# A change to a kernel

A Trainium2 kernel in raw Bass. Each change is traced through the code before it is run; then its result is given, and at the end why.

## The inputs

The reference program's inputs, by name, type and shape:

~~~text
x: float32 [8, 256, 320]
ctx_768: float32 [8, 77, 192]
L0_xattn_Wq: float32 [320, 320]
L0_xattn_Wk: float32 [192, 320]
L0_xattn_Wv: float32 [192, 320]
L0_xattn_Wq_ca: float32 [4, 320]
L0_xattn_Wk_ca: float32 [192, 320]
L0_xattn_Wv_ca: float32 [192, 320]
L0_xattn_Wout: float32 [320, 320]
L0_xattn_b_out: float32 [320]
L1_xattn_Wq: float32 [320, 320]
L1_xattn_Wk: float32 [192, 320]
L1_xattn_Wv: float32 [192, 320]
L1_xattn_Wo: float32 [320, 320]
L1_xattn_bo: float32 [320]
~~~

## The kernel

This version passes the check below. Parts that the changes do not touch are left out, as marked.

~~~python
import concourse.bass as bass
from concourse import mybir
from contextlib import ExitStack
import numpy as np
B, SQ, H = 8, 256, 320
CTX, CAD, T = 77, 192, 4
QT = SQ // 128
CK = CAD // 2
XG = [112, 112, 96]
HEADS0, D0, KEYS0 = 8, 40, CTX - T
HG0 = [3, 3, 2]
G0 = [h * D0 for h in HG0]
HEADS1, D1, KEYS1 = 20, 16, CTX
HG1 = [7, 7, 6]
# ... lines 15 to 21 stand in the diff
HT = HEADS0 * T
SCALE0, SCALE1 = float(D0) ** -0.5, float(D1) ** -0.5
JOBS_A, JOBS_B = 32, 24
# ... lines 25 to 31 stand in the diff
        k = 0
        while k < keys:
            tile, row = divmod(h * keys + k, 128)
            n = min(keys - k, 128 - row)
            out.append((h, k, n, tile, row))
            k += n
# ... lines 38 to 43 stand in the diff
    out = []
    for tile, (o, n) in enumerate(VT):
# ... lines 46 to 50 left out
def v_loads(hg, keys, tiles):
    full = [n * keys // 128 for n in hg]
    rest = [n * keys % 128 for n in hg]
    out = [(128, g, 1, 0, full[g]) for g in range(3) if full[g] > 1] or [(128, 0, 3, 0, 1)]
# ... lines 55 to 61 stand in the diff
    c = {}
    c["ident"] = np.eye(128)
    head0 = np.zeros((128, 3))
    head1 = np.zeros((128, 7))
    head8 = np.zeros((128, 3, HEADS0))
# ... lines 67 to 70 left out
    for g in range(3):
        for r in range(G0[g]):
            head8[r, g, HO0[g] + r // D0] = 1
    head96 = np.zeros((128, HEADS0))
# ... lines 75 to 92 stand in the diff
        expand[ch % 96, ch // 96, q] = 1
# ... lines 94 to 96 left out
def xattn_kernel(nc, t):
# ... lines 98 to 100 left out
    with es:
        def sb(name, shape, dt=f32):
            return es.enter_context(nc.sbuf_tensor(name, shape, dt))
        def sem(name):
            return es.enter_context(nc.semaphore(name))
        small = sb("small", [128, sum(SMALL.values())])
# ... lines 107 to 113 stand in the diff
        wq1, bias0, bias1 = (wide[:, :, a:a + n] for a, n in zip(o, WIDE.values()))
        whi = sb("whi", [112, 3, sum(SPLIT.values())], f32r)
# ... lines 116 to 137 left out
        q1hi = sb("q1hi", [119, 3, SQ], f32r)
# ... lines 139 to 141 left out
        k1hi = sb("k1hi", [119, T1 * 128], f32r)
        k1lo = sb("k1lo", [112, T1 * 128], f32r)
# ... lines 144 to 170 stand in the diff
        mx2 = sb("mx2", [96, 2 * HEADS0])
        sh2 = sb("sh2", [96, 2 * HEADS0, T])
        e2 = sb("e2", [96, 2 * HEADS0, T])
        sum2 = sb("sum2", [96, 2 * HEADS0])
        rc2 = sb("rc2", [96, 2 * HEADS0])
        p2 = sb("p2", [96, 2 * HEADS0, T])
        x1 = sb("x1", [112, 3, SQ])
        x1res = sb("x1res", [112, 3, SQ])
        def inside(buf, at=0):
            flat = buf if len(buf.shape) == 2 else buf[:, :, :].rearrange("p a n -> p (a n)")
            return flat[0:CK, at:at + 2 * H].rearrange("p (j n) -> p j n", j=2)
        p1flat = p1[:, :, :].rearrange("p a q -> p (a q)")
        kt1flat = kt1lo[:, :, :, :].rearrange("p g b k -> p (g b k)")
        wk0, wv0, wkca, wvca = inside(kt1flat), inside(kt1flat, 2 * H), inside(x1), inside(x1res)
# ... lines 185 to 192 stand in the diff
        v2w = p1flat[:, 4 * SQ:4 * SQ + 2 * H].rearrange("p (a n) -> p a n", a=2)
        bank = [es.enter_context(nc.psum_tensor(f"bank{i}", [128, 512], f32)) for i in range(8)]
        def dram(name, shape, dt=f32):
            return nc.dram_tensor(name, shape, dt, kind="Internal").ap()
        sel_d = [dram("sel0_scratch", (HEADS0, T0 * 128)), dram("sel1_scratch", (7, T1 * 128))]
        v0_d = dram("v0_scratch", (B, HEADS0, KEYS0, D0))
        v1_d = dram("v1_scratch", (B, HEADS1, KEYS1, D1))
        wk2_d = dram("wk2_scratch", (B, 128, PAIRS, HT))
# ... lines 201 to 207 stand in the diff
        full_b = [sem(f"bank_b{i}_full") for i in range(4)]
        free_b = [sem(f"bank_b{i}_drained") for i in range(4)]
        kv0_in, kv1_in, kvca_in, wq0t_in = (sem(n) for n in ("kv0_weights_loaded", "kv1_weights_loaded", "kvca_weights_loaded", "wq0t_loaded"))
        wsplit_in, ca_in, small_in, wide_in, wo0_in, expand_in, vones_in = (
            sem(n) for n in ("split_weights_loaded", "ca_loaded", "small_loaded", "wide_loaded", "wo0_loaded", "expand_loaded", "value_ones_loaded"))
        sel_copied = sem("sel_copied")
        sel_ready = sem("sel_loaded")
        ones_stored = sem("missing_heads_ones_stored")
        setup_full = sem("setup_bank_full")
        setup_copied, setup_k_split, k_hi_step = sem("setup_bank_copied"), sem("setup_k_split"), sem("setup_k_hi")
        init_dve = sem("dve_buffers_initialised")
# ... lines 219 to 225 stand in the diff
        v2w_stored, wk2_stored = sem("v2w_stored"), sem("wk2_stored")
        xt_in, xres_in, xkeys_in, v2w_in, v0c_in, v1c_in = (
            sem(n) for n in ("xt_loaded", "xres_loaded", "xkeys_loaded", "v2w_loaded", "v0c_loaded", "v1c_loaded"))
        q0hi_ready, q0hi2_ready, q1hi_ready = sem("q0hi_ready"), sem("q0hi2_ready"), sem("q1hi_ready")
        mt0_placed, mt1_placed = sem("mt0_placed"), sem("mt1_placed")
        g_hi = sem("g_hi_written")
# ... lines 232 to 243 stand in the diff
        def at(b, n, k):
            return b * n + k
        def wait(eng, s, b, n, k):
            v = at(b, n, k)
            if not isinstance(v, int) or v > 0:
                eng.wait_ge(s, v)
# ... lines 250 to 255 left out
        def a_drained(eng, b, *jobs):
# ... lines 257 to 266 stand in the diff
        def b_free(pe, b, j):
            if not isinstance(b, int) or uses_b(b, j) > 0:
                pe.wait_ge(free_b[j % 4], uses_b(b, j))
        def b_full(eng, b, j):
            eng.wait_ge(full_b[j % 4], uses_b(b, j) + 1)
        def bank_a(j):
            return bank[j % 4]
        def bank_b(j):
            return bank[4 + j % 4]
# ... lines 276 to 299 left out
        def _(sp):
# ... lines 301 to 307 left out
            def load_v2w(b):
# ... lines 309 to 317 stand in the diff
                rows_of = src[b].rearrange("h k d -> (h k) d")
                for rows, g, groups, tile, tiles in loads:
# ... lines 320 to 340 left out
            for w, name, done in ((wkca, "wkca", kvca_in), (wvca, "wvca", kvca_in), (wk1, "wk1", kv1_in), (wv1, "wv1", kv1_in)):
                sp.dma_start(w, t[name].rearrange("(j p) n -> p j n", p=CK)).then_inc(done, 16)
# ... lines 343 to 351 stand in the diff
            sp.dma_start(k0hi[120:128, :].bitcast(f32), sel_d[0]).then_inc(sel_ready, 16)
# ... lines 353 to 355 left out
            def store_v(stage, dst, keys, first_job, done):
                for tile, row, n, b, k in v_pieces(keys):
                    setup_drained(sp, first_job + tile)
                    sp.dma_start(dst[b, :, k:k + n, :].rearrange("h k d -> k h d"),
                                 stage[row:row + n, tile, :].rearrange("k (h d) -> k h d", d=dst.shape[3])).then_inc(done, 16)
# ... lines 361 to 367 stand in the diff
                        wait(sp, xtlo_ready, b, 1, 1)
                        load_xt(b + 1)
                if do_a:
# ... lines 371 to 373 left out
                    sp.dma_start(q0hi[120:128, :, :].bitcast(f32), mt0[:, :].bitcast(f32).unsqueeze(1).to_broadcast([HEADS0, 3, SQ])).then_inc(mt0_placed, 16)
# ... lines 375 to 395 stand in the diff
                        sp.dma_start(denc_d[odd], uc[64 * odd + D0:64 * odd + D0 + 1, :, :]).then_inc(denc_st, 16)
                    wait(sp, denc_st, b, 32, 32)
                    sp.dma_start(denc[:, :], denc_d.rearrange("o p c -> (o p c)").rearrange("(r n) -> r n", r=128)).then_inc(denc_in, 16)
                    a_drained(sp, b, A_U + 2)
                    sp.dma_start(den0_d[:, 0:2, :], u0[120:123, 0:2, :]).then_inc(den0_st, 16)
                    sp.dma_start(den0_d[0:HG0[2], 2, :], u0[G0[2]:G0[2] + HG0[2], 2, :]).then_inc(den0_st, 16)
# ... lines 402 to 406 left out
                    for odd in range(2):
                        sp.dma_start(rbc[64 * odd:64 * odd + D0, :, :],
                                     rc_d[odd].unsqueeze(0).to_broadcast([D0, PAIRS, CAD])).then_inc(rbc_in, 16)
                if do_a:
                    if isinstance(b, int) and b == 0:
                        setup_drained(sp, S_WK2 + 1)
# ... lines 413 to 425 stand in the diff
                        load_v(0, b + 1)
                if do_c:
                    b_drained(sp, b - 1, B_O + 1)
# ... lines 429 to 450 left out
        def _(pe):
            mm, tr = nc.tensor.matmul, nc.tensor.transpose
# ... lines 453 to 456 left out
            def setup_k(w, keys, rows, offs, job):
                for g, half in HALVES:
                    ps = setup_free_bank(job)
# ... lines 460 to 481 left out
            def setup_ca_products():
# ... lines 483 to 493 left out
                for half in range(2):
                    ps = setup_free_bank(S_V2W + half)
# ... lines 496 to 504 left out
            def body(b, do_a, do_b, do_c, more_a):
# ... lines 506 to 519 left out
                def products(out, w, cols, hi, lo):
                    last = None
                    for k in range(3):
                        r = XG[k]
                        for n, (wpart, part) in enumerate(((w[0], hi), (w[0], lo), (w[1], hi))):
                            last = mm(out, wpart[0:r, k, cols], part[0:r, k, :], start=k == n == 0, stop=k == n == 2)
# ... lines 526 to 544 stand in the diff
                        wait(pe, k1_ready, b - 1, 1, 1)
                    for i in range(first, last_):
# ... lines 547 to 579 left out
                if do_a:
# ... lines 581 to 588 left out
                    for i in range(3):
                        a_free(pe, b, A_SM + i)
                        for q, g in (((i, 0), (i, 1)) if i < 2 else ((0, 2), (1, 2))):
                            cols = (HG0[g] * KEYS0 + 1) // 2 * 2
                            c = (220 * g) if i < 2 else 146 * q
                            last = mm(bank_a(A_SM + i)[:, c:c + cols], q0hi[0:120, g, q * 128:(q + 1) * 128],
# ... lines 595 to 601 stand in the diff
                    a_free(pe, b, A_M)
# ... lines 603 to 610 stand in the diff
                    setup_k(wk1, KEYS1, XG, XO, S_K1)
                def layer0_scores(i):
# ... lines 613 to 618 left out
                    for e in range(2):
                        tile = 2 * i + e
                        g = TILE_GROUP0[tile][0]
                        ps = bank_a(A_ST + i)[:, e * SQ:(e + 1) * SQ]
                        keys = slice(tile * 128, (tile + 1) * 128)
# ... lines 624 to 642 left out
                if do_a:
                    wait(pe, mtc_placed, b, 16, 16)
                    for c in range(3):
                        for k in range(QT):
                            job = A_CT + 2 * c + k
                            a_free(pe, b, job)
                            mm(bank_a(job)[:, :], gst[:, k * 128:(k + 1) * 128], cast[:, c * 512:(c + 1) * 512], start=True, stop=True)\
# ... lines 650 to 660 stand in the diff
                        a_drained(pe, b, *(range(A_CT, A_CT + 4), range(A_CT + 4, A_CT + 6))[i])
                        a_free(pe, b, A_CU + i)
                        for e in range(2):
                            for k in range(QT):
                                for odd in range(2):
                                    h = 4 * i + 2 * e + odd
# ... lines 667 to 672 stand in the diff
                        a_drained(pe, b, A_ST + g)
                        a_free(pe, b, A_U + g)
                        rows = G0[g] + HG0[g]
# ... lines 676 to 679 left out
                if isinstance(b, int) and b == 0:
                    setup_ca_products()
# ... lines 682 to 688 stand in the diff
                            tile = 2 * i + e
                            g = TILE_GROUP1[tile][0]
                            ps = bank_b(B_ST + i)[:, e * SQ:(e + 1) * SQ]
                            keys, r = slice(tile * 128, (tile + 1) * 128), XG[g]
                            mm(ps, k1hi[:, keys], q1hi[:, g, :], start=True, stop=False)
                            mm(ps, k1hi[0:r, keys], q1lo[0:r, g, :], start=False, stop=False)
                            last = mm(ps, k1lo[0:r, keys], q1hi[0:r, g, :], start=False, stop=True)
                        last.then_inc(full_b[(B_ST + i) % 4], 1)
# ... lines 697 to 705 stand in the diff
                    a_free(pe, b, A_S2)
                    for p in range(PAIRS):
# ... lines 708 to 738 left out
        def _(act):
            def copy(out, in_):
                return nc.scalar.activation(out, in_, ACT.Copy)
# ... lines 742 to 750 left out
            copy(whi[:, :, :].rearrange("p g n -> p (g n)"), w_whole).then_inc(whi_ready, 1)
# ... lines 752 to 763 stand in the diff
                if do_a:
                    a_full(act, b, A_Q01)
                    copy(q0hi[0:120, 0:2, :], bank_a(A_Q01)[0:120, :].rearrange("p (g q) -> p g q", q=SQ)).then_inc(q0hi_ready, 1)
# ... lines 767 to 770 left out
                if isinstance(b, int) and b == 1:
                    act.wait_ge(wk2_stored, 16 * PAIRS)
                    act.wait_ge(v2w_stored, 16)
                    act.wait_ge(v1_stored, 16 * len(v_pieces(KEYS1)))
                if do_b:
                    for i in range(2):
                        b_full(act, b - 1, B_Q + i)
# ... lines 778 to 785 stand in the diff
                        nc.scalar.activation(p0[:, 2 * i:2 * i + 2, :].rearrange("p a q -> p (a q)"), bank_a(A_ST + i)[:, :], ACT.Exp, scale=SCALE0)\
# ... lines 787 to 793 left out
                if do_a:
                    wait(act, hsc_ready, b, 1, 0)
                    for i in range(2):
# ... lines 797 to 802 stand in the diff
                        rows = G0[g] + HG0[g]
                        copy(u0[0:rows, g, :], bank_a(A_U + g)[0:rows, 0:SQ]).then_inc(free_a[(A_U + g) % 4], 1)
# ... lines 805 to 814 stand in the diff
                        setup_copy(S_WK2 + half, (wk2[:, 2 * half:2 * half + 2, :].rearrange("p a n -> p (a n)"), setup_bank(S_WK2 + half)[:, :]))
# ... lines 816 to 818 left out
                if do_b:
                    for i in range(T1 // 2):
# ... lines 821 to 828 stand in the diff
                    a_drained(act, b, A_TR)
# ... lines 830 to 832 left out
        def _(dve):
            tt, cp = nc.vector.tensor_tensor, nc.vector.tensor_copy
# ... lines 835 to 841 stand in the diff
            nc.vector.memset(rbc[:, :, :].rearrange("p a c -> p (a c)"), 1.0)
# ... lines 843 to 846 left out
            nc.vector.memset(xkeys[:, :, :, D0:D0 + 1].rearrange("p k h d -> p (k h) d"), 1.0).then_inc(init_dve, 1)
            def split_k(hi, lo, keys, rows, first, done):
                for i, (g, half) in enumerate(HALVES):
# ... lines 850 to 852 left out
                    ps = setup_bank(first + i)[0:rows[g], 0:4 * keys]
# ... lines 854 to 875 left out
            def body(b, do_a, do_b, do_c, more_a):
# ... lines 877 to 912 left out
                if do_a:
                    for i in range(3):
                        a_full(dve, b, A_SM + i)
                        if i < 2:
                            dst = negm0[:, i, 0:6].rearrange("p (g h) -> p g h", g=2)
                            src = bank_a(A_SM + i)[:, 0:440].rearrange("p (g k) -> p g k", g=2)[:, :, 0:219]\
                                .rearrange("p g (h k) -> p g h k", k=KEYS0)
                        else:
                            dst = negm0[:, :, 6:8]
                            src = bank_a(A_SM + i)[:, 0:292].rearrange("p (q h k) -> p q h k", q=2, k=KEYS0)
# ... lines 923 to 930 left out
                if do_a:
                    a_full(dve, b, A_M)
                    cp(mtc[:, :], bank_a(A_M)[0:NC, SQ:SQ + 128]).then_inc(mtc_ready, 1)
                    cp(mt0[0:HEADS0, :], bank_a(A_M)[0:HEADS0, 0:SQ]).then_inc(free_a[A_M % 4], 1)
                if isinstance(b, int) and b == 0:
                    mask_kv2()
                    split_k(kt1hi, kt1lo, KEYS1, XG, S_K1, 6)
                if do_b:
# ... lines 939 to 959 stand in the diff
                if do_a:
                    wait(dve, den0_in, b, 16, 16)
                    nc.vector.reciprocal(rec0[:, :], den0[:, :]).then_inc(rec0_ready, 1)
                    wait(dve, rbc_in, b, 32, 32)
                    tt(hsc[:, :, :], uc[:, :, :], rbc[:, :, :], ALU.mult).then_inc(hsc_ready, 1)
# ... lines 965 to 1001 left out
        def _(pool):
# ... lines 1003 to 1007 left out
            def build_cast(b):
                nc.gpsimd.tensor_tensor(cast[0:96, :].rearrange("p (h c) -> p h c", c=CAD),
# ... lines 1010 to 1027 stand in the diff
                    (kt1hi, kt1lo, head1, k1hi, k1lo, HG1, XG, TO1, KEYS1, k1_ready))[layer]
# ... lines 1029 to 1036 left out
            def split_x(b):
                wait(pool, xthi_ready, b, 1, 1)
                nc.gpsimd.tensor_tensor(xtlo[:, :, :], xt[:, :, :], xthi[:, :, :].bitcast(f32), ALU.subtract).then_inc(xtlo_ready, 1)
            split_x(0)
            pool.wait_ge(ca_split, 2)
            build_cast(0)
# ... lines 1043 to 1049 stand in the diff
                        pool.wait_ge(vones_in, 32)
                        setup_drained(pool, S_K1 + 5)
# ... lines 1052 to 1067 stand in the diff
                        b_drained(pool, b - 1, B_O, B_O + 1)
# ... lines 1069 to 1077 left out
def kernel(**inputs):
# ... lines 1079 to 1083 left out
    wq0t = np.zeros((H, PAIRS, 2, 64), np.float32)
# ... lines 1085 to 1088 left out
    def groups(w, sizes, rows):
# ... lines 1090 to 1117 left out
~~~

## The check

Each version is built for the chip and then run in the instruction-level simulator with its race detector on. The run must end, and the outputs must be finite and agree with the reference within bounds. A version can fail by a data race, a semaphore race, a deadlock, NaN or inf, wrong values, a read of memory that it has not written, or a refusal by the build. The simulator fills memory that was never written with NaN and refuses most reads of bytes that still belong to an earlier tile.

## Change 1, to the kernel above

~~~diff
--- before.py
+++ after.py
@@ -15,7 +15,8 @@
 TILES0 = [2, 2, 2]
 TILES1 = [5, 5, 4]
 T0, T1 = sum(TILES0), sum(TILES1)
-V0C, V1C = 3 * D0 + 3, 7 * D1 + 7
+V0C = 3 * D0 + 3
+VD1 = D1 + 1
 CCOL = HEADS0 * CAD
 NC = CCOL // 128
 PAIRS = HEADS0 // 2
@@ -25,7 +26,8 @@
 USES_A, USES_B = JOBS_A // 4, JOBS_B // 4
 A_Q01, A_Q2G, A_CS, A_SM, A_M, A_ST, A_CT, A_CU, A_U, A_S2, A_TR, A_EX, A_O = (
     0, 1, 2, 8, 11, 12, 15, 21, 23, 26, 27, 28, 29)
-B_Q, B_SM, B_M, B_ST, B_O, B_U = 0, 2, 10, 12, 19, 21
+B_Q, B_U, B_SM, B_M, B_T, B_ST, B_O = 0, 2, 4, 12, 13, 15, 22
+LATE_B = (B_U, B_U + 1, B_T, B_T + 1, B_O, B_O + 1)
 def pieces(heads, keys):
     out = []
     for h in range(heads):
@@ -38,6 +40,9 @@
     return out
 def offsets(sizes):
     return [sum(sizes[:i]) for i in range(len(sizes))]
+TILE_HEADS1 = [(7 * g + 128 * a // KEYS1, (min(128 * a + 128, HG1[g] * KEYS1) - 1) // KEYS1 - 128 * a // KEYS1 + 1)
+               for g in range(3) for a in range(TILES1[g])]
+HT1 = max(n for _, n in TILE_HEADS1)
 TO0, TO1, HO0, HO1, GO0, XO = (offsets(s) for s in (TILES0, TILES1, HG0, HG1, G0, XG))
 VT = [(o, min(128, B * CTX - o)) for o in range(0, B * CTX, 128)]
 def v_pieces(keys):
@@ -55,7 +60,7 @@
     return out + [(rest[0], 0, 2, full[0], 1), (rest[2], 2, 1, full[2], 1)]
 LOADS0, LOADS1 = v_loads(HG0, KEYS0, TILES0), v_loads(HG1, KEYS1, TILES1)
 N_V0, N_V1 = 16 * len(LOADS0), 16 * len(LOADS1)
-SMALL = {"ident": 128, "head0": 3, "head1": 7, "head8": 3 * HEADS0, "head96": HEADS0, "vhead0": T0 * 3, "vhead1": T1 * 7}
+SMALL = {"ident": 128, "head0": 3, "head1": 7, "head8": 3 * HEADS0, "head96": HEADS0, "vhead0": T0 * 3, "vhead1": T1 * HT1}
 WIDE = {"wq1": H, "b0": 1, "b1": 1}
 SPLIT = {"wq0": H, "wca": 3 * HT, "wo1": H}
 def constants():
@@ -75,18 +80,23 @@
     for i in range(3 * HT):
         head96[i, i % HT // T] = 1
     c["head0"], c["head1"], c["head8"], c["head96"] = head0, head1, head8.reshape(128, -1), head96
-    for name, hg, to, ho, keys, tiles, cols, d in (("0", HG0, TO0, HO0, KEYS0, T0, V0C, D0), ("1", HG1, TO1, HO1, KEYS1, T1, V1C, D1)):
-        sel = np.zeros((HEADS0 if name == "0" else hg[0], tiles, 128))
-        v = np.zeros((128, tiles, cols))
+    for name, hg, to, ho, keys, tiles, d in (("0", HG0, TO0, HO0, KEYS0, T0, D0), ("1", HG1, TO1, HO1, KEYS1, T1, D1)):
+        layer0 = name == "0"
+        sel = np.zeros((HEADS0 if layer0 else hg[0], tiles, 128))
+        v = np.zeros((128, tiles, V0C)) if layer0 else np.zeros((128, tiles, HT1, VD1))
+        mask = np.zeros((128, tiles, hg[0] if layer0 else HT1))
         for g in range(3):
             for h, _, n, tile, row in pieces(hg[g], keys):
-                sel[h + (ho[g] if name == "0" else 0), to[g] + tile, row:row + n] = 1
-                v[row:row + n, to[g] + tile, hg[g] * d + h] = 1
+                a = to[g] + tile
+                sel[h + (ho[g] if layer0 else 0), a, row:row + n] = 1
+                if layer0:
+                    v[row:row + n, a, hg[g] * d + h] = 1
+                    mask[row:row + n, a, h] = 1
+                else:
+                    in_tile = ho[g] + h - TILE_HEADS1[a][0]
+                    v[row:row + n, a, in_tile, d] = 1
+                    mask[row:row + n, a, in_tile] = 1
         c["sel" + name], c["vone" + name] = sel.reshape(len(sel), -1), v.reshape(128, -1)
-        mask = np.zeros((128, tiles, hg[0]))
-        for g in range(3):
-            for h, _, n, tile, row in pieces(hg[g], keys):
-                mask[row:row + n, to[g] + tile, h] = 1
         c["vhead" + name] = mask.reshape(128, -1)
     expand = np.zeros((96, 2, SQ))
     for q, ch in enumerate(np.linspace(0, CAD - 1, SQ).astype(np.int64)):
@@ -107,7 +117,7 @@
         o = offsets(list(SMALL.values()))
         ident, head0, head1, head8, head96, vhead0, vhead1 = (small[:, a:a + n] for a, n in zip(o, SMALL.values()))
         head8 = head8.rearrange("p (g h) -> p g h", g=3)
-        vhead0, vhead1 = vhead0.rearrange("p (a h) -> p a h", h=3), vhead1.rearrange("p (a h) -> p a h", h=7)
+        vhead0, vhead1 = vhead0.rearrange("p (a h) -> p a h", h=3), vhead1.rearrange("p (a h) -> p a h", h=HT1)
         expand = sb("expand", [96, 2, SQ])
         wide = sb("wide", [112, 3, sum(WIDE.values())])
         o = offsets(list(WIDE.values()))
@@ -144,27 +154,28 @@
         v0c = sb("v0c", [128, T0, D0])
         v1c = sb("v1c", [128, T1, D1])
         v0 = sb("v0", [128, T0, V0C])
-        v1 = sb("v1", [128, T1, V1C])
+        v1 = sb("v1", [128, T1, HT1, VD1])
+        zeros = sb("zeros", [1, HEADS1 * VD1], f32r)
         negm0 = sb("negm0", [128, QT, HEADS0])
-        negm1 = sb("negm1", [128, QT, 21])
+        negm1 = sb("negm1", [128, QT, HEADS1])
         negmc = sb("negmc", [128, NC])
         mt0 = sb("mt0", [HEADS0, SQ], f32r)
-        mt1 = sb("mt1", [7, 3, SQ], f32r)
+        mt1 = sb("mt1", [HEADS1, SQ], f32r)
         mtc = sb("mtc", [NC, 128], f32r)
         p0 = sb("p0", [128, T0, SQ])
         p1 = sb("p1", [128, T1, SQ])
         pc = sb("pc", [128, QT, CCOL])
         u0 = sb("u0", [V0C, 3, SQ])
-        u1 = sb("u1", [120, 3, SQ])
+        heads1 = sb("heads1", [128, QT, 384])
         uc = sb("uc", [128, PAIRS, CAD])
         den0, rec0 = (sb(n, [128, 3 * HG0[0] * QT]) for n in ("den0", "rec0"))
-        den1, rec1 = (sb(n, [128, 3 * HG1[0] * QT]) for n in ("den1", "rec1"))
+        rec1 = sb("rec1", [128, QT, HEADS1])
         denc, recc = sb("denc", [128, CCOL // 128]), sb("recc", [128, CCOL // 128])
         rb = sb("rb", [120, 3, SQ])
         rbc = sb("rbc", [128, PAIRS, CAD])
         at0 = sb("at0", [128, 3, SQ])
-        at1hi = sb("at1hi", [112, 3, SQ], f32r)
-        at1lo = sb("at1lo", [112, 3, SQ], f32r)
+        at1 = sb("at1", [120, 2, 3, SQ], f32r)
+        at1hi, at1lo = (at1[0:112, i, :, :] for i in range(2))
         hsc = sb("hsc", [128, PAIRS, CAD])
         wk2b = sb("wk2b", [128, PAIRS, HT])
         s2t = sb("s2t", [HT, CAD])
@@ -185,8 +196,8 @@
         split_cols = 3 * sum(SPLIT.values())
         w_whole = p1flat[0:112, 0:split_cols]
         wk1, wv1 = inside(p1flat, split_cols), inside(p1flat, split_cols + 2 * H)
-        wq0t = v1[0:120, :, :].rearrange("p a c -> p (a c)")[:, 0:3 * PAIRS * 128].rearrange("p (g n) -> p g n", g=3)
-        k2bd, v2bd = rb, u1
+        wq0t = at1[:, :, :, :].bitcast(f32).rearrange("p i g q -> p (i g q)").rearrange("p (g n) -> p g n", g=3)
+        k2bd, v2bd = rb, heads1[:, :, :].rearrange("p q n -> p (q n)").rearrange("p (g n) -> p g n", g=3)
         ca_whole = p0[0:3 * HT, :, :].rearrange("p a q -> p (a q)")
         vstage = pc[:, :, :].rearrange("p a n -> p (a n)")[:, 0:5 * H].rearrange("p (a n) -> p a n", a=5)
         wk2 = p1[:, 0:4, :]
@@ -201,7 +212,6 @@
         v2w_d = dram("v2w_scratch", (B, HT, H))
         mtc_d = dram("mtc_scratch", (NC, 128))
         den0_d, r0_d = (dram(n, (HG0[0], 3, SQ)) for n in ("den0_scratch", "rec0_scratch"))
-        den1_d, r1_d = (dram(n, (HG1[0], 3, SQ)) for n in ("den1_scratch", "rec1_scratch"))
         denc_d, rc_d = dram("denc_scratch", (2, PAIRS, CAD)), dram("recc_scratch", (2, PAIRS, CAD))
         full_a = [sem(f"bank_a{i}_full") for i in range(4)]
         free_a = [sem(f"bank_a{i}_drained") for i in range(4)]
@@ -219,7 +229,7 @@
         init_pool = sem("pool_buffers_initialised")
         ca_split, whi_ready, wlo_ready = sem("ca_split"), sem("weights_high_ready"), sem("weights_low_ready")
         xthi_ready, xtlo_ready = sem("xthi_ready"), sem("xtlo_ready")
-        at1_whole, at1hi_ready = sem("at1_whole"), sem("at1hi_ready")
+        heads1_ready, at1hi_ready = sem("heads1_normalised"), sem("at1hi_ready")
         v0_stored, v1_stored = sem("v0_stored"), sem("v1_stored")
         kv2_masked = sem("k2_v2_masked")
         dve_init_step = sem("dve_init_step")
@@ -232,12 +242,12 @@
         k0_ready, k1_ready = (sem(n) for n in ("k0_ready", "k1_ready"))
         v0_ready, v1_ready, cast_ready = sem("v0_ready"), sem("v1_ready"), sem("cast_ready")
         mtc_ready, mtc_st, mtc_placed = sem("mtc_ready"), sem("mtc_stored"), sem("mtc_placed")
-        den0_st, den1_st, denc_st = sem("den0_stored"), sem("den1_stored"), sem("denc_stored")
-        den0_in, den1_in, denc_in = (sem(n) for n in ("den0_gathered", "den1_gathered", "denc_gathered"))
+        den0_st, denc_st = sem("den0_stored"), sem("denc_stored")
+        den0_in, denc_in = (sem(n) for n in ("den0_gathered", "denc_gathered"))
         rec0_ready, rec1_ready, recc_ready = (sem(n) for n in ("rec0_ready", "rec1_ready", "recc_ready"))
-        rec0_st, rec1_st, recc_st = (sem(n) for n in ("rec0_stored", "rec1_stored", "recc_stored"))
-        rb0_in, rb1_in, rbc_in = (sem(n) for n in ("rb0_spread", "rb1_spread", "rbc_spread"))
-        at0_ready, at1_ready, hsc_ready = (sem(n) for n in ("at0_ready", "at1_ready", "hsc_ready"))
+        rec0_st, recc_st = (sem(n) for n in ("rec0_stored", "recc_stored"))
+        rb0_in, rbc_in = (sem(n) for n in ("rb0_spread", "rbc_spread"))
+        at0_ready, hsc_ready = (sem(n) for n in ("at0_ready", "hsc_ready"))
         wk2b_in, p2_ready = sem("wk2b_loaded"), sem("p2_ready")
         e2_ready, soft2 = sem("e2_ready"), sem("soft2_step")
         x1res_ready, out_stored = sem("x1res_ready"), sem("out_stored")
@@ -257,10 +267,12 @@
             for j in jobs:
                 wait(eng, free_a[j % 4], b, USES_A, j // 4 + 1)
         def uses_b(b, j):
-            if isinstance(b, int) and b == B:
-                return b * USES_B - 1
-            none_yet = isinstance(b, int) and b == 0 and j < B_O
-            return b * USES_B + (j // 4 - (1 if j % 4 in (B_O % 4, (B_O + 1) % 4) and not none_yet else 0))
+            first, none_left = isinstance(b, int) and b == 0, isinstance(b, int) and b == B
+            same_bank = range(j % 4, JOBS_B, 4)
+            missing = sum(1 for i in same_bank if i in LATE_B and (i < j or not first))
+            if none_left:
+                missing += sum(1 for i in same_bank if i not in LATE_B and i < j)
+            return b * USES_B + (j // 4 - missing)
         def b_drained(eng, b, *jobs):
             for j in jobs:
                 eng.wait_ge(free_b[j % 4], uses_b(b, j) + 1)
@@ -309,9 +321,6 @@
                 sp.dma_start(wo0[96:128, 2, :], v2w_d[b, :, :]).then_inc(v2w_in, 16)
             def load_wk2(b):
                 sp.dma_start(wk2b[:, :, :], wk2_d[b, :, :, :]).then_inc(wk2b_in, 16)
-            def spread(src, heads, d, done):
-                sp.dma_start(rb[0:heads * d, :, :], src.rearrange("h g q -> h (g q)").unsqueeze(1).to_broadcast([heads, d, 3 * SQ]))\
-                    .then_inc(done, 16)
             def load_v(layer, b):
                 src, dst, loads, ho, to, keys, done = (
                     (v0_d, v0c, LOADS0, HO0, TO0, KEYS0, v0c_in), (v1_d, v1c, LOADS1, HO1, TO1, KEYS1, v1c_in))[layer]
@@ -343,9 +352,9 @@
             sp.dma_start(wq0t, t["wq0t"]).then_inc(wq0t_in, 16)
             sp.dma_start(wo0[:, :, :], t["wo0"]).then_inc(wo0_in, 16)
             sp.dma_start(v0[:, :, :].rearrange("p a c -> p (a c)"), t["vone0"]).then_inc(vones_in, 16)
+            sp.dma_start(v1[:, :, :, :].rearrange("p a h d -> p (a h d)"), t["vone1"]).then_inc(vones_in, 16)
             sp.wait_ge(init_dve, 1)
-            for den_d, heads in ((den0_d, HG0), (den1_d, HG1)):
-                sp.dma_start(den_d[heads[2]:heads[0], 2, :], rbc[0:1, 0:2, 0:128]).then_inc(ones_stored, 16)
+            sp.dma_start(den0_d[HG0[2]:HG0[0], 2, :], rbc[0:1, 0:2, 0:128]).then_inc(ones_stored, 16)
             load_xkeys(0)
             sp.wait_ge(init_pool, 1)
             sp.wait_ge(sel_copied, 32)
@@ -361,7 +370,7 @@
                 sp.wait_ge(done, 16 * len(v_pieces(keys)))
             store_v(vstage, v0_d, KEYS0, S_V0, v0_stored)
             load_v(0, 0)
-            sp.wait_ge(ones_stored, 32)
+            sp.wait_ge(ones_stored, 16)
             def body(b, do_a, do_b, do_c, more_a):
                 if do_a:
                     if more_a:
@@ -375,21 +384,10 @@
                 if do_a:
                     wait(sp, mtc_st, b, 16, 16)
                     sp.dma_start(cast[96:97, :].bitcast(f32), mtc_d.rearrange("j c -> (j c)").unsqueeze(0)).then_inc(mtc_placed, 16)
-                if do_c:
-                    b_drained(sp, b - 2, B_U + 2)
-                    sp.dma_start(den1_d[:, 0:2, :], u1[112:119, 0:2, :]).then_inc(den1_st, 16)
-                    sp.dma_start(den1_d[0:HG1[2], 2, :], u1[96:102, 2, :]).then_inc(den1_st, 16)
-                    wait(sp, den1_st, b - 2, 32, 32)
-                    sp.dma_start(den1[:, :], den1_d.rearrange("h g q -> (h g q)").rearrange("(r n) -> r n", r=128)).then_inc(den1_in, 16)
-                if do_c:
-                    wait(sp, rec1_ready, b - 2, 1, 1)
-                    sp.dma_start(r1_d.rearrange("h g q -> (h g q)").rearrange("(r n) -> r n", r=128), rec1[:, :]).then_inc(rec1_st, 16)
-                if do_b:
-                    b_drained(sp, b - 1, B_M + 1)
-                    sp.dma_start(q1hi[112:119, :, :].bitcast(f32), mt1[:, :, :].bitcast(f32)).then_inc(mt1_placed, 16)
-                if do_c:
-                    wait(sp, rec1_st, b - 2, 16, 16)
-                    spread(r1_d, HG1[0], D1, rb1_in)
+                if do_b:
+                    b_drained(sp, b - 1, B_M)
+                    for g in range(3):
+                        sp.dma_start(q1hi[112:112 + HG1[g], g, :].bitcast(f32), mt1[HO1[g]:HO1[g] + HG1[g], :].bitcast(f32)).then_inc(mt1_placed, 16)
                 if do_a:
                     a_drained(sp, b, A_CU, A_CU + 1)
                     for odd in range(2):
@@ -413,13 +411,12 @@
                         for p in range(PAIRS):
                             sp.dma_start(wk2_d[:, :, p, :].rearrange("b r n -> r b n"), wk2[:, p, :].rearrange("r (b n) -> r b n", b=B))\
                                 .then_inc(wk2_stored, 16)
-                        sp.dma_start(v1[:, :, :].rearrange("p a c -> p (a c)"), t["vone1"]).then_inc(vones_in, 16)
                         setup_drained(sp, S_V2W + 1)
                         sp.dma_start(v2w_d.rearrange("(j b) r n -> (b r) j n", j=2), v2w).then_inc(v2w_stored, 16)
                     wait(sp, rec0_ready, b, 1, 1)
                     sp.dma_start(r0_d.rearrange("h g q -> (h g q)").rearrange("(r n) -> r n", r=128), rec0[:, :]).then_inc(rec0_st, 16)
                     wait(sp, rec0_st, b, 16, 16)
-                    spread(r0_d, HG0[0], D0, rb0_in)
+                    sp.dma_start(rb[:, :, :], r0_d.rearrange("h g q -> h (g q)").unsqueeze(1).to_broadcast([HG0[0], D0, 3 * SQ])).then_inc(rb0_in, 16)
                 if do_a:
                     if more_a:
                         wait(sp, v0_ready, b, 1, 1)
@@ -526,19 +523,31 @@
                     return last
                 def output_projection(i):
                     if i == 0:
-                        wait(pe, at1_ready, b - 2, 2, 2)
+                        b_drained(pe, b - 1, B_T, B_T + 1)
                     b_free(pe, b - 1, B_O + i)
                     for e, m in enumerate(((0, 1), (2,))[i]):
                         last = products(bank_b(B_O + i)[0:XG[m], e * SQ:(e + 1) * SQ], wo1, slice(XO[m], XO[m] + XG[m]), at1hi, at1lo)
                     last.then_inc(full_b[(B_O + i) % 4], 1)
-                def layer1_values(b1, g):
-                    b_drained(pe, b1, *range(B_ST + TO1[g] // 2, B_ST + (TO1[g] + TILES1[g] + 1) // 2))
-                    b_free(pe, b1, B_U + g)
-                    rows = HG1[g] * (D1 + 1)
-                    for tile in range(TILES1[g]):
-                        last = mm(bank_b(B_U + g)[0:rows, 0:SQ], v1[:, TO1[g] + tile, 0:rows], p1[:, TO1[g] + tile, :],
-                                  start=tile == 0, stop=tile == TILES1[g] - 1)
-                    last.then_inc(full_b[(B_U + g) % 4], 1)
+                def layer1_values():
+                    wait(pe, v1_ready, b - 2, 1, 1)
+                    for q in range(QT):
+                        b_free(pe, b - 1, B_U + q)
+                        mm(bank_b(B_U + q)[:, 0:HEADS1 * VD1], zeros[:, 0:128], zeros[:, :], start=True, stop=False)
+                        for tile, (h, n) in enumerate(TILE_HEADS1):
+                            if q == 0 and tile % 2 == 0:
+                                b_drained(pe, b - 2, B_ST + tile // 2)
+                            last = mm(bank_b(B_U + q)[:, h * VD1:(h + n) * VD1], p1[:, tile, q * 128:(q + 1) * 128],
+                                      v1[:, tile, 0:n, :].rearrange("p h d -> p (h d)"), start=False, stop=tile == T1 - 1)
+                        last.then_inc(full_b[(B_U + q) % 4], 1)
+                def layer1_heads():
+                    for i, gs in enumerate(((0, 1), (2,))):
+                        b_free(pe, b - 1, B_T + i)
+                        wait(pe, heads1_ready, b - 2, 2, 2)
+                        for e, g in enumerate(gs):
+                            for q in range(QT):
+                                last = tr(bank_b(B_T + i)[0:XG[g], e * SQ + q * 128:e * SQ + (q + 1) * 128],
+                                          heads1[:, q, XO[g]:XO[g] + XG[g]], ident[:, :])
+                        last.then_inc(full_b[(B_T + i) % 4], 1)
                 def layer1_maxima(q, first, last_):
                     if q == first == 0:
                         wait(pe, q1hi_ready, b - 1, 2, 2)
@@ -595,7 +604,7 @@
                                       k0hi[0:120, 256 * g:256 * g + cols], start=True, stop=True)
                         last.then_inc(full_a[(A_SM + i) % 4], 1)
                 if do_c:
-                    layer1_values(b - 2, 1)
+                    layer1_values()
                 if do_a:
                     a_drained(pe, b, A_SM, A_SM + 1, A_SM + 2)
                     a_drained(pe, b, A_CS + 2, A_CS + 3, A_CS + 4, A_CS + 5)
@@ -603,8 +612,6 @@
                     for q in range(QT):
                         tr(bank_a(A_M)[0:HEADS0, q * 128:(q + 1) * 128], negm0[:, q, :], ident[:, :])
                     tr(bank_a(A_M)[0:NC, SQ:SQ + 128], negmc[:, :], ident[:, :]).then_inc(full_a[A_M % 4], 1)
-                if do_c:
-                    layer1_values(b - 2, 2)
                 if isinstance(b, int) and b == 0:
                     setup_ca()
                     pe.wait_ge(kv1_in, 32)
@@ -650,11 +657,10 @@
                                 .then_inc(full_a[job % 4], 1)
                 if do_b:
                     b_drained(pe, b - 1, *range(B_SM + 4, B_SM + 8))
+                    b_free(pe, b - 1, B_M)
                     for q in range(QT):
-                        b_free(pe, b - 1, B_M + q)
-                        for g in range(3):
-                            last = tr(bank_b(B_M + q)[0:7, g * 128:(g + 1) * 128], negm1[:, q, 7 * g:7 * g + 7], ident[:, :])
-                        last.then_inc(full_b[(B_M + q) % 4], 1)
+                        last = tr(bank_b(B_M)[0:HEADS1, q * 128:(q + 1) * 128], negm1[:, q, :], ident[:, :])
+                    last.then_inc(full_b[B_M % 4], 1)
                 if do_a:
                     wait(pe, xkeys_in, b, 16, 16)
                     for i in range(2):
@@ -667,6 +673,8 @@
                                     last = mm(bank_a(A_CU + i)[64 * odd:64 * odd + 64, e * CAD:(e + 1) * CAD], xkeys[:, k, h, :],
                                               pc[:, k, h * CAD:(h + 1) * CAD], start=k == 0, stop=k == QT - 1)
                         last.then_inc(full_a[(A_CU + i) % 4], 1)
+                if do_c:
+                    layer1_heads()
                 if do_a:
                     wait(pe, v0_ready, b, 1, 1)
                     for g in range(3):
@@ -682,7 +690,7 @@
                     setup_v(wv1, S_V1)
                 if do_b:
                     b_drained(pe, b - 1, B_Q, B_Q + 1)
-                    wait(pe, mt1_placed, b - 1, 16, 16)
+                    wait(pe, mt1_placed, b - 1, 48, 48)
                     for i in range(T1 // 2):
                         b_free(pe, b - 1, B_ST + i)
                         for e in range(2):
@@ -697,9 +705,6 @@
                 if do_c:
                     output_projection(0)
                     output_projection(1)
-                if do_b:
-                    wait(pe, v1_ready, b - 1, 1, 1)
-                    layer1_values(b - 1, 0)
                 if do_a:
                     wait(pe, hsc_ready, b, 1, 1)
                     wait(pe, wk2b_in, b, 16, 16)
@@ -752,12 +757,6 @@
             def split_x(b):
                 wait(act, xt_in, b, 16, 16)
                 copy(xthi[:, :, :], xt[:, :, :]).then_inc(xthi_ready, 1)
-            def copy_u1(b1, *groups):
-                wait(act, at1_ready, b1, 2, 0)
-                for g in groups:
-                    b_full(act, b1, B_U + g)
-                    rows = HG1[g] * (D1 + 1)
-                    copy(u1[0:rows, g, :], bank_b(B_U + g)[0:rows, 0:SQ]).then_inc(free_b[(B_U + g) % 4], 1)
             split_x(0)
             setup_v(vstage, S_V0)
             def body(b, do_a, do_b, do_c, more_a):
@@ -778,8 +777,6 @@
                         dst, src = ((q1hi[0:112, 0:2, :], bank_b(B_Q)[0:112, :].rearrange("p (g q) -> p g q", q=SQ)),
                                     (q1hi[0:96, 2, :], bank_b(B_Q + 1)[0:96, 0:SQ]))[i]
                         copy(dst, src).then_inc(q1hi_ready, 1)
-                if do_c:
-                    copy_u1(b - 2, 1, 2)
                 if do_a:
                     for i in range(3):
                         a_full(act, b, A_ST + i)
@@ -797,6 +794,12 @@
                         a_full(act, b, A_CU + i)
                         copy(uc[:, 2 * i:2 * i + 2, :].rearrange("p e c -> p (e c)"), bank_a(A_CU + i)[:, 0:2 * CAD])\
                             .then_inc(free_a[(A_CU + i) % 4], 1)
+                if do_c:
+                    b_full(act, b - 1, B_T)
+                    copy(at1hi[:, 0:2, :].rearrange("p g q -> p (g q)"), bank_b(B_T)[0:112, :]).then_inc(at1hi_ready, 1)
+                    b_full(act, b - 1, B_T + 1)
+                    copy(at1hi[0:96, 2, :], bank_b(B_T + 1)[0:96, 0:SQ]).then_inc(at1hi_ready, 1)
+                if do_a:
                     wait(act, at0_ready, b, 2, 0)
                     for g in range(3):
                         a_full(act, b, A_U + g)
@@ -805,10 +808,6 @@
                 if do_a and more_a:
                     a_full(act, b, A_U + 2)
                     split_x(b + 1)
-                if do_c:
-                    wait(act, at1_whole, b - 2, 2, 2)
-                    copy(at1hi[:, 0:2, :], u1[0:112, 0:2, :])
-                    copy(at1hi[0:96, 2, :], u1[0:96, 2, :]).then_inc(at1hi_ready, 1)
                 if isinstance(b, int) and b == 0:
                     act.wait_ge(wlo_ready, 1)
                     for half in range(2):
@@ -821,8 +820,6 @@
                         b_full(act, b - 1, B_ST + i)
                         nc.scalar.activation(p1[:, 2 * i:2 * i + 2, :].rearrange("p a q -> p (a q)"), bank_b(B_ST + i)[:, :], ACT.Exp, scale=SCALE1)\
                             .then_inc(free_b[(B_ST + i) % 4], 1)
-                if do_b:
-                    copy_u1(b - 1, 0)
                 if do_a:
                     a_full(act, b, A_S2)
                     copy(s2t[:, :], bank_a(A_S2)[0:HT, 0:CAD]).then_inc(free_a[A_S2 % 4], 1)
@@ -835,7 +832,7 @@
             nc.vector.memset(xkeys[:, :, :, :].rearrange("p k h d -> p (k h d)"), 0.0).then_inc(dve_init_step, 1)
             nc.vector.memset(q0lo[:, 2, :].bitcast(f32), 0.0)
             nc.vector.memset(q1hi[96:119, 2, :].bitcast(f32), 0.0)
-            nc.vector.memset(negm1[:, :, 20:21], 0.0)
+            nc.vector.memset(zeros[:, :].bitcast(f32), 0.0)
             nc.vector.memset(q0hi[:, 2, :].bitcast(f32), 0.0)
             nc.vector.memset(at0[:, 2, :], 0.0)
             nc.vector.memset(x1res[96:112, 2, :], 0.0)
@@ -939,21 +936,23 @@
                     layer1_maxima(0)
                     layer1_maxima(1)
                 if do_c:
-                    wait(dve, den1_in, b - 2, 16, 16)
-                    nc.vector.reciprocal(rec1[:, :], den1[:, :]).then_inc(rec1_ready, 1)
-                if do_b:
                     for q in range(QT):
-                        b_full(dve, b - 1, B_M + q)
-                        cp(mt1[:, :, q * 128:(q + 1) * 128], bank_b(B_M + q)[0:7, 0:384].rearrange("p (g q) -> p g q", g=3))\
-                            .then_inc(free_b[(B_M + q) % 4], 1)
+                        b_full(dve, b - 1, B_U + q)
+                        ps = bank_b(B_U + q)[:, 0:HEADS1 * VD1].rearrange("p (h d) -> p h d", d=VD1)
+                        nc.vector.reciprocal(rec1[:, q, :].unsqueeze(2), ps[:, :, D1:VD1]).then_inc(rec1_ready, 1)
+                        wait(dve, rec1_ready, b - 2, 2, q + 1)
+                        tt(heads1[:, q, 0:H].rearrange("p (h d) -> p h d", d=D1), ps[:, :, 0:D1],
+                           rec1[:, q, :].unsqueeze(2).to_broadcast([128, HEADS1, D1]), ALU.mult)\
+                            .then_inc(heads1_ready, 1).then_inc(free_b[(B_U + q) % 4], 1)
+                if do_b:
+                    b_full(dve, b - 1, B_M)
+                    cp(mt1[:, :], bank_b(B_M)[0:HEADS1, 0:SQ]).then_inc(free_b[B_M % 4], 1)
                 if do_c:
-                    wait(dve, rb1_in, b - 2, 16, 16)
-                    tt(u1[0:112, 0:2, :], u1[0:112, 0:2, :], rb[0:112, 0:2, :], ALU.mult).then_inc(at1_whole, 1)
-                    tt(u1[0:96, 2, :], u1[0:96, 2, :], rb[0:96, 2, :], ALU.mult).then_inc(at1_whole, 1)
-                if do_c:
-                    wait(dve, at1hi_ready, b - 2, 1, 1)
-                    tt(at1lo[:, 0:2, :], u1[0:112, 0:2, :], at1hi[:, 0:2, :].bitcast(f32), ALU.subtract).then_inc(at1_ready, 1)
-                    tt(at1lo[0:96, 2, :], u1[0:96, 2, :], at1hi[0:96, 2, :].bitcast(f32), ALU.subtract).then_inc(at1_ready, 1)
+                    for i, (r, gs) in enumerate(((112, slice(0, 2)), (96, slice(2, 3)))):
+                        wait(dve, at1hi_ready, b - 2, 2, i + 1)
+                        n = (gs.stop - gs.start) * SQ
+                        tt(at1lo[0:r, gs, :], bank_b(B_T + i)[0:r, 0:n].rearrange("p (g q) -> p g q", q=SQ),
+                           at1hi[0:r, gs, :].bitcast(f32), ALU.subtract).then_inc(free_b[(B_T + i) % 4], 1)
                 if do_a:
                     wait(dve, denc_in, b, 16, 16)
                     nc.vector.reciprocal(recc[:, :], denc[:, :]).then_inc(recc_ready, 1)
@@ -1010,18 +1009,19 @@
                                         (ca[:, b, :] if isinstance(b, int) else ca[:, bass.ds(b, 1), :].rearrange("p o c -> p (o c)"))
                                         .bitcast(f32).unsqueeze(1).to_broadcast([96, HEADS0, CAD]),
                                         head96[0:96, :].unsqueeze(2).to_broadcast([96, HEADS0, CAD]), ALU.mult).then_inc(cast_ready, 1)
-            def build_v(layer, b):
-                vc, mask, v, hg, to, tiles, d, ready, loaded, count = (
-                    (v0c, vhead0, v0, HG0, TO0, TILES0, D0, v0_ready, v0c_in, N_V0),
-                    (v1c, vhead1, v1, HG1, TO1, TILES1, D1, v1_ready, v1c_in, N_V1))[layer]
-                wait(pool, loaded, b, count, count)
+            def build_v0(b):
+                wait(pool, v0c_in, b, N_V0, N_V0)
                 for g in range(3):
-                    a, n, h = to[g], tiles[g], hg[g]
+                    a, n, h = TO0[g], TILES0[g], HG0[g]
                     last = nc.gpsimd.tensor_tensor(
-                        v[:, a:a + n, 0:h * d].rearrange("p a (h d) -> p a h d", d=d),
-                        vc[:, a:a + n, :].unsqueeze(2).to_broadcast([128, n, h, d]),
-                        mask[:, a:a + n, 0:h].unsqueeze(3).to_broadcast([128, n, h, d]), ALU.mult)
-                last.then_inc(ready, 1)
+                        v0[:, a:a + n, 0:h * D0].rearrange("p a (h d) -> p a h d", d=D0),
+                        v0c[:, a:a + n, :].unsqueeze(2).to_broadcast([128, n, h, D0]),
+                        vhead0[:, a:a + n, 0:h].unsqueeze(3).to_broadcast([128, n, h, D0]), ALU.mult)
+                last.then_inc(v0_ready, 1)
+            def build_v1(b):
+                wait(pool, v1c_in, b, N_V1, N_V1)
+                nc.gpsimd.tensor_tensor(v1[:, :, :, 0:D1], v1c[:, :, :].unsqueeze(2).to_broadcast([128, T1, HT1, D1]),
+                                        vhead1[:, :, :].unsqueeze(3).to_broadcast([128, T1, HT1, D1]), ALU.mult).then_inc(v1_ready, 1)
             def build_k(layer, b):
                 hi, lo, mask, khi, klo, hg, rows, to, keys, ready = (
                     (kt0hi, kt0lo, head0, k0hi, k0lo, HG0, G0, TO0, KEYS0, k0_ready),
@@ -1043,7 +1043,7 @@
             setup_drained(pool, S_K0 + 5)
             build_k(0, 0)
             pool.wait_ge(vones_in, 16)
-            build_v(0, 0)
+            build_v0(0)
             def body(b, do_a, do_b, do_c, more_a):
                 if do_b:
                     if isinstance(b, int) and b == 1:
@@ -1052,16 +1052,16 @@
                     else:
                         b_full(pool, b - 2, B_ST + T1 // 2 - 1)
                     build_k(1, b - 1)
-                    if not isinstance(b, int) or b > 1:
-                        b_full(pool, b - 2, B_U + 2)
-                    build_v(1, b - 1)
+                    if do_c:
+                        b_full(pool, b - 1, B_U + 1)
+                    build_v1(b - 1)
                 if do_a and more_a:
                     a_full(pool, b, A_CT + 5)
                     build_cast(b + 1)
                     a_full(pool, b, A_ST + 2)
                     build_k(0, b + 1)
                     a_full(pool, b, A_U + 2)
-                    build_v(0, b + 1)
+                    build_v0(b + 1)
                     split_x(b + 1)
                 if do_b:
                     if do_c:
~~~

### Trace

1. The diff, in order.
 - Constants: `V1C` goes; `VD1`=17, `TILE_HEADS1` and `HT1` arrive; B jobs are renumbered, with `LATE_B`.
 - `constants()`: `vone1` and `vhead1` are laid out per tile.
 - Buffers: `v1` becomes [128,14,HT1,17]; `zeros`, `heads1` and `at1` are new; `negm1`, `mt1` and `rec1` are reshaped; `u1` and `den1` go. `wq0t` moves from `v1` to `at1`, and `v2bd` to `heads1`.
 - Scratch and semaphores of the `den1`/`rec1` round trip go; `heads1_ready` arrives; `uses_b` is rewritten.
 - SP: the `vone1` load moves from body 0 to just after `vone0`; `ones_stored` is 16; three `mt1` DMAs per body.
 - PE: `layer1_values` uses queries as output rows; `layer1_heads` transposes; there is one `B_M` job.
 - ACT, DVE: `at1hi` and `at1lo` come from PSUM; DVE normalises into `heads1`.
 - Pool: `build_v0` and `build_v1` are separated.

2. Head ranges. In a group of 539 rows, tile 0 covers heads 0..1 (n=2), tile 1 covers 1..3 (n=3), tile 2 covers 3..4 (2), tile 3 covers 4..6 (3), tile 4 only head 6 (1). In group 2, tile 3 ends at row 461, head 5 (n=2). `HT1`=3 and `in_tile` stays in 0..2. The last column written is 20*17=340, below the 512 of a bank.

3. Do the accumulations survive partial column ranges? Each bank first gets `mm(..., zeros[:, 0:128], zeros[:, :], start=True, stop=False)` over all 340 columns and 128 rows. The later fourteen use `start=False`. The Trainium skill's PSUM page says that the first clears the bank's bits and sets those of its columns, so the rest add onto zero. `zeros` is written by the DVE memset under that name in setup; PE reads it first in body 2, after many increments that DVE issues later. Closed.

4. B job counts. Bank 0 holds 0,4,8,12,16,20, none late. Bank 1 holds 1,5,9,13,17,21, with 13 late. Bank 2 holds 2,6,10,14,18,22, with 2,14,22 late. Bank 3 holds 3,7,11,15,19,23, with 3,23 late. In body 1 (index 0), `uses_b(0,15)` = 3-1 = 2: jobs 7 and 11 precede 15. In body 2, `uses_b(1,3)` = 6+0-2 = 4: jobs 7,11,15,19 have run. For index 8, job 14 gives 48+3-(3 late + jobs 6,10) = 46, and the earlier uses are 6*8-3=45 plus job 2, also 46. The formula agrees at first, middle and last. The lines choosing static bodies are left out.

5. `p1` and `v1` reuse. PE waits `b_drained(pe, b - 2, B_ST + tile // 2)` for even tiles, so from body 3 on both tiles of each exp are covered; in body 2 it is PE's earlier `b_free` for job `B_Q + 1` that covers them. Pool's next `build_v1` waits `b_full(pool, b - 1, B_U + 1)`, posted by the last matmul of q=1; in-order matmul completion covers q=0. ACT's next exps follow new `B_ST` fulls, which PE posts after both `B_U` jobs. Closed by these waits.

6. DVE normalisation. The reciprocal reads columns 16 of each 17, and `wait(dve, rec1_ready, b - 2, 2, q + 1)` orders its own read of `rec1`: values 1, 2, then 3, 4. The product has one PSUM and one SBUF tensor input, legal. It frees the bank and raises `heads1_ready`; PE waits for both. Transposes read columns 0:112, 112:224, 224:320, all within the written 320.

7. `at1hi`/`at1lo`. ACT copies from `B_T`, raising `at1hi_ready`; DVE waits 1, then 2, before reading the same bank, so no two engines meet there. DVE's release lets `output_projection` begin. ACT's next overwrite waits for the next `B_T`, behind the old projection on PE. Closed.

8. `mt1`. One [20,256] copy, three DMAs for rows 0:7, 7:14, 14:20. They land at partitions 112:119 and, for g=2, 112:118; row 118 of g=2 keeps the memset zero. PE waits 48 per body, all three together. Closed.

9. Aliases. `wq0t` needs 3*4*128=1536 columns; `at1` has 2*3*256=1536 on 120 partitions. `v2bd` gets 768 columns of `heads1`. Both new owners are first written in body 2, after setup. The buffer total shrinks (`v1` goes from 1666 to 714 floats per partition), so space is no issue.

10. `vones_in`. SP now issues, with nothing between:
 `sp.dma_start(v0..., t["vone0"]).then_inc(vones_in, 16)`
 `sp.dma_start(v1..., t["vone1"]).then_inc(vones_in, 16)`
Pool, before its first `build_v0(0)`, still has `pool.wait_ge(vones_in, 16)`. Can the second DMA's increments meet it? Before the change `vone1` was issued in body 0 after SP's `a_drained(sp, b, A_U + 2)`. PE needed `v0_ready` for that job, and Pool raises it only past this wait. So formerly only `vone0` could supply the 16. That chain is now gone: both are in flight from the start.

11. Does something else order them? Pool first waits `setup_drained(pool, S_K0 + 5)`, which tracks K weight products, not `v0`. SP's next wait, `init_dve`, is DVE's memset. The DMA page of the Trainium skill states that two DMAs in flight sharing one semaphore can satisfy a wait by mixed engine completions, and that DMAs from one queue are not FIFO. So 16 may be eight increments from each, while `vone0` is still writing `v0`.

12. The consequence: `build_v0` writes `v0[:, a:a+n, 0:h*D0]` while the `vone0` DMA may still write zeros over those columns. That is also an unordered write pair, but its cause is the ambiguous threshold 16. The later `pool.wait_ge(vones_in, 32)` in body 1 takes the total and is sound, though too late for `v0`. Other multi-DMA waits printed, such as `denc_st` 32, `kv1_in` 32 and `mt1_placed` 48, take totals; this one takes half.

13. Weighing. Arithmetic, banks, aliases and `uses_b` hold on the printed lines. The wait of 16 on a semaphore that two simultaneous DMAs raise is present on every schedule and comes in setup, ahead of the first body. A detector that reasons over orderings should object to the semaphore first; the write pair on `v0` is the second reading. The forecast is a semaphore race.

Verdict before the run: it fails with a semaphore race (chance of passing: 10 in 100).

### Result

The version was refused by the build.

~~~text
AssertionError: I-2703: 2 semaphore updates (heads1_normalised, bank_b2_drained) on one instruction; bass accepts 1. The compiler would reject bank_b2_drained. Put bank_b2_drained on a later instruction.
  line 829, in xattn_kernel: @block.vector
  line 999, in _: schedule(dve, body)
  line 306, in schedule: body(b, True, True, True, True)
  line 946, in body: .then_inc(heads1_ready, 1).then_inc(free_b[(B_U + q) % 4], 1)
~~~

## Trying a fix

The build allows 1 semaphore update on an instruction like this DVE product. Line 946 of the change puts 2 on the DVE product, `heads1_ready` and `free_b[(B_U + q) % 4]`, which is `bank_b2_drained` for q=0. A repair must tell PE both that `heads1` is written and that the bank is free. `free_b` says both, so `layer1_heads` can wait for jobs `B_U` and `B_U + 1`. Two hidden faults are mended too. Step 11 found the wait of 16 on `vones_in`, which needs 32. DVE also calls both `layer1_maxima` before draining `B_U`. Job 6 shares bank 2 with job 2, so PE likely waits for DVE's release of job 2 while DVE waits for job 6. Draining `B_U` first breaks that cycle.

~~~diff
--- before.py
+++ after.py
@@ -230,5 +230,5 @@
         ca_split, whi_ready, wlo_ready = sem("ca_split"), sem("weights_high_ready"), sem("weights_low_ready")
         xthi_ready, xtlo_ready = sem("xthi_ready"), sem("xtlo_ready")
-        heads1_ready, at1hi_ready = sem("heads1_normalised"), sem("at1hi_ready")
+        at1hi_ready = sem("at1hi_ready")
         v0_stored, v1_stored = sem("v0_stored"), sem("v1_stored")
         kv2_masked = sem("k2_v2_masked")
@@ -543,5 +543,5 @@
                     for i, gs in enumerate(((0, 1), (2,))):
                         b_free(pe, b - 1, B_T + i)
-                        wait(pe, heads1_ready, b - 2, 2, 2)
+                        b_drained(pe, b - 1, B_U, B_U + 1)
                         for e, g in enumerate(gs):
                             for q in range(QT):
@@ -933,7 +933,4 @@
                     mask_kv2()
                     split_k(kt1hi, kt1lo, KEYS1, XG, S_K1, 6)
-                if do_b:
-                    layer1_maxima(0)
-                    layer1_maxima(1)
                 if do_c:
                     for q in range(QT):
@@ -944,6 +941,8 @@
                         tt(heads1[:, q, 0:H].rearrange("p (h d) -> p h d", d=D1), ps[:, :, 0:D1],
                            rec1[:, q, :].unsqueeze(2).to_broadcast([128, HEADS1, D1]), ALU.mult)\
-                            .then_inc(heads1_ready, 1).then_inc(free_b[(B_U + q) % 4], 1)
-                if do_b:
+                            .then_inc(free_b[(B_U + q) % 4], 1)
+                if do_b:
+                    layer1_maxima(0)
+                    layer1_maxima(1)
                     b_full(dve, b - 1, B_M)
                     cp(mt1[:, :], bank_b(B_M)[0:HEADS1, 0:SQ]).then_inc(free_b[B_M % 4], 1)
@@ -1043,5 +1042,5 @@
             setup_drained(pool, S_K0 + 5)
             build_k(0, 0)
-            pool.wait_ge(vones_in, 16)
+            pool.wait_ge(vones_in, 32)
             build_v0(0)
             def body(b, do_a, do_b, do_c, more_a):
~~~

Each changed DVE product now carries one update. In body 2 the new PE waits are 4 on bank 2 and 5 on bank 3, and later increments are ordered behind the counted ones. PE posts `B_U` before `A_M`, so DVE can drain it before the maxima without a new cycle. The wait of 32 takes the total of both value loads. The remaining risk is the left-out order of the maxima on PE and unseen uses of the moved buffers. Chance of passing: 72 in 100.

The patched version was refused by the build.

~~~text
DOES NOT COMPILE: [INTERNAL_ERROR] [NCC_INLA001] Unhandled exception with message: === BIR verification failed ===
Reason: Instruction output is consumed by FP32r matmult I-1376 but is not rounded to FP32r
Instruction: I-66
Opcode: DMACopy
Instruction Source: (DMACopy: I-66)Source Kernel "kernel:"File "kernel.py",line 352
Output index: 0
Argument AP:
Access Pattern: [[1536,120],[1,1536]]
Offset: 0
Memory Location: {at1}@SB<0,205440>(120x6144)#Internal DebugInfo: <at1||[120, 2, 3, 256]>
~~~

### A second try, on top of the first

The double update is gone; the compiler back end now shows a fault it hid. Line 352 is the `wq0t` DMA. It writes 1536 unrounded floats on 120 partitions of `at1`, which the FP32r matmul I-1376 reads, likely in `output_projection`. Step 9 checked only size and order. The line that set it off is the move of `wq0t` into `at1`. The repair puts `wq0t` in plain fp32 storage idle until its products end. `v1` held it before; 31 rows of 3 by 17 give 1581 columns, enough for 1536, and `v1` takes the first 14. Then `vone1` must again load after `setup_drained(sp, S_WK2 + 1)`, and Pool's first wait returns to 16: 32 would deadlock, and 16 is then unambiguous.

~~~diff
--- before.py
+++ after.py
@@ -155,5 +155,6 @@
         v1c = sb("v1c", [128, T1, D1])
         v0 = sb("v0", [128, T0, V0C])
-        v1 = sb("v1", [128, T1, HT1, VD1])
+        v1_room = sb("v1", [128, 31, HT1, VD1])
+        v1 = v1_room[:, 0:T1, :, :]
         zeros = sb("zeros", [1, HEADS1 * VD1], f32r)
         negm0 = sb("negm0", [128, QT, HEADS0])
@@ -197,5 +198,5 @@
         w_whole = p1flat[0:112, 0:split_cols]
         wk1, wv1 = inside(p1flat, split_cols), inside(p1flat, split_cols + 2 * H)
-        wq0t = at1[:, :, :, :].bitcast(f32).rearrange("p i g q -> p (i g q)").rearrange("p (g n) -> p g n", g=3)
+        wq0t = v1_room[0:120, :, :, :].rearrange("p a h d -> p (a h d)")[:, 0:3 * PAIRS * 128].rearrange("p (g n) -> p g n", g=3)
         k2bd, v2bd = rb, heads1[:, :, :].rearrange("p q n -> p (q n)").rearrange("p (g n) -> p g n", g=3)
         ca_whole = p0[0:3 * HT, :, :].rearrange("p a q -> p (a q)")
@@ -353,5 +354,4 @@
             sp.dma_start(wo0[:, :, :], t["wo0"]).then_inc(wo0_in, 16)
             sp.dma_start(v0[:, :, :].rearrange("p a c -> p (a c)"), t["vone0"]).then_inc(vones_in, 16)
-            sp.dma_start(v1[:, :, :, :].rearrange("p a h d -> p (a h d)"), t["vone1"]).then_inc(vones_in, 16)
             sp.wait_ge(init_dve, 1)
             sp.dma_start(den0_d[HG0[2]:HG0[0], 2, :], rbc[0:1, 0:2, 0:128]).then_inc(ones_stored, 16)
@@ -412,4 +412,5 @@
                             sp.dma_start(wk2_d[:, :, p, :].rearrange("b r n -> r b n"), wk2[:, p, :].rearrange("r (b n) -> r b n", b=B))\
                                 .then_inc(wk2_stored, 16)
+                        sp.dma_start(v1[:, :, :, :].rearrange("p a h d -> p (a h d)"), t["vone1"]).then_inc(vones_in, 16)
                         setup_drained(sp, S_V2W + 1)
                         sp.dma_start(v2w_d.rearrange("(j b) r n -> (b r) j n", j=2), v2w).then_inc(v2w_stored, 16)
@@ -1042,5 +1043,5 @@
             setup_drained(pool, S_K0 + 5)
             build_k(0, 0)
-            pool.wait_ge(vones_in, 32)
+            pool.wait_ge(vones_in, 16)
             build_v0(0)
             def body(b, do_a, do_b, do_c, more_a):
~~~

No raw input DMA now lands in `at1`, so its FP32r readers see only ACT and DVE outputs. Storage for `v1` is 1581 floats against 1666 in the passing kernel, and `mt1` goes from 768 to 256, which together outweigh the 340 of `zeros`, so the total stays below that kernel's. The second value load again follows Pool's first wait through `v0_ready`, `A_U` and the setup drain, and Pool still takes 32 in body 1. The schedule has not been simulated yet, so an ordering fault in left-out lines is the main risk. Chance of passing: 72 in 100.

The patched version passed the check.

The run confirms that the patched version builds and passes the check, though it was not run on a chip. It cures both refusals. Given up are the early `vone1` load, the move of `wq0t` and the maxima ahead of the normalisation on DVE. That reorder rests on left-out lines and was not tested alone, nor was the race on `vones_in`; placing the I-1376 read in `output_projection` is also a guess.

## Why change 1 failed

The rule for the first refusal comes from the message: "bass accepts 1". Before the change the two roles stood on separate instructions: the ACT copy into `u1` was the last reader of the bank and carried only the `free_b` increment, and each DVE multiply that followed carried only `at1_whole`. Merging them made the product both last reader and writer.

The second refusal has its own rule, from the compiler back end: for a raw input DMA like this one, an output that an FP32r matmul consumes must be rounded to FP32r; its message names the buffer `at1`. The later ACT and DVE writes to `at1` did not satisfy it here, where the raw weights and the matmul operand share that buffer. Before the change `at1hi` and `at1lo` were separate buffers written only by ACT and DVE, and `wq0t` lay in the fp32 buffer `v1`. Each refusal precedes any run.

On a chip. The build refuses this version, so no program exists and nothing reaches a chip.

The trace in hindsight. Step 6 went wrong. It says the product "frees the bank and raises `heads1_ready`" and checks only the operands, calling them legal. It assumed that one instruction could carry two semaphore updates. The chained `.then_inc(...).then_inc(...)` was printed, while every complete instruction printed in the old kernel has at most one; that contrast called for a check of the builder's limit.

Step 9 also closed too early. It compared columns, partitions and time of first write, but not the dtype: `at1` is declared `f32r`, and `wq0t` reaches it through `.bitcast(f32)`. Step 13 repeats the error where it says that the aliases hold.

Step 13 then ranked a setup ordering fault first, although a refusal by the build precedes any run. That fault, from steps 10 to 12, was never run alone. The failing code issues the `vone0` and `vone1` loads together on `vones_in`, with Pool waiting for 16, so it is likely a real semaphore race. The patched version lacks it: `vone1` is issued in body 0 after SP's `a_drained(sp, b, A_U + 2)`. That job needs `v0_ready`, which Pool raises only after passing the wait for 16.

The trace also did not compare the order of DVE's `layer1_maxima` calls and its `B_U` drain with PE's job order on bank 2. The first try's cycle there is likely, but no run showed it.

To carry over. When a rewrite merges two roles into one instruction, such as the last read of a bank and the write of a result, count the `.then_inc` calls on it: this builder accepts at most one `.then_inc` per instruction. When it moves an alias, compare dtypes as well as sizes and times, above all where the new buffer is `f32r`. Do this before weighing races, since a build refusal comes first.
